# Graph layer, then a top-2 mixture-of-experts feed-forward block

A Trainium2 kernel in raw Bass, and a series of changes to it. Each change is traced through the code, then its result is given.

All five engines first run a software-pipelined loop over units of four graphs. GPSIMD, scalar, vector and tensor engines pass tiles through six-slot rings and PSUM banks, and each hand-over is ordered by a counting semaphore. GPSIMD then fills further constants and counts them on `consts`, while the vector engine picks two experts per token, maps each pair to an index and ranks tokens within each pair. Rounds of 16 one-hot matmuls over eight-slot buffers `lo_hot` and `hi_step` build the token lists, ordered by `hot_ok`, `step_ok` and `acc_ps`. A second pipelined loop gathers rows by indirect DMA, applies the two experts of each tile with weights split into high and low halves, and scatters the results.

## The inputs

The reference program's inputs, by name, type and shape:

~~~text
x: float32 [128, 128, 128]
adj: float32 [128, 128, 128]
L0_gnn_W: float32 [128, 128]
L0_gnn_b: float32 [128]
L0_ffn_Wr: float32 [128, 8]
L0_ffn_br: float32 [8]
L0_ffn_ln_g: float32 [8, 128]
L0_ffn_ln_b: float32 [8, 128]
L0_ffn_W1: float32 [8, 128, 512]
L0_ffn_b1: float32 [8, 512]
L0_ffn_W2: float32 [8, 512, 128]
L0_ffn_b2: float32 [8, 128]
~~~

## The kernel

This version passes the check below. Parts that the changes do not touch are left out, as marked.

~~~python
from contextlib import ExitStack
import concourse.bass as bass
from concourse import mybir
F32, F16, BF16 = mybir.dt.float32, mybir.dt.float16, mybir.dt.bfloat16
I32, U32 = mybir.dt.int32, mybir.dt.uint32
ALU = mybir.AluOpType
ACT = mybir.ActivationFunctionType
AX = mybir.AxisListType
P = 128
EPS = 1e-5
TINY = 1.2e-38
WSCALE = 64.0
GPU = 4
DVE_STEP = 5
ACT_XN = 2
WB = 16
RING_A, RING_B = 6, 6
W1_STAGE, W2_STAGE = 3, 4
def ge(eng, sem, count, most=None):
    if isinstance(count, int) and most is not None:
        count = min(count, most)
    if not isinstance(count, int) or count > 0:
        eng.wait_ge(sem, count)
class Time:
    def __init__(self, ring, i, k, active):
        self.ring, self.i, self.k, self.active = ring, i, k, active
    def unit(self, stage):
        m, r = self.i + (self.k - stage) // self.ring, (self.k - stage) % self.ring
        return self.ring * m + r, m, r
def steps(eng, ring, units, last_stage, step, start_round=None):
    def one(i, k, active):
        if k == 0 and start_round:
            start_round(i)
        step(Time(ring, i, k, active))
    def peeled(t):
        one(t // ring, t % ring, [0 <= t - s < units for s in range(last_stage + 1)])
    for t in range(2 * ring):
        peeled(t)
    with eng.Fori(2, units // ring) as i:
        for k in range(ring):
            one(i, k, [True] * (last_stage + 1))
    for t in range(units // ring * ring, units + last_stage):
        peeled(t)
class Offsets:
    def __init__(self, eng, name, table, most):
        self.eng, self.table, self.most = eng, table, most
        self.regs = [eng.alloc_register(f"{name}_offset{n}") for n in range(2 * (RING_B + 1))]
    def load(self, i):
        at = self.table[:, :, :].rearrange("o t n -> o (t n)")
        self.eng.load(self.regs, at[0:1, bass.ds(2 * RING_B * i, 2 * (RING_B + 1))])
        self.values = [self.eng.snap(reg, min_val=0, max_val=self.most) for reg in self.regs]
    def of(self, t, stage, n):
        return self.values[2 * (t.k - stage + W2_STAGE) + n]
def pick(ap, u):
    return ap[bass.ds(u, 1)].rearrange("o n c d -> (o n) c d")
def gnn_moe(nc, x, adj, gnn_w, gnn_b, wr, br, ln_g, ln_b, w1, b1, w2, b2, out):
    B, N, D = x.shape
    E, _, H = w1.shape
    HJ = H // P
    TOKENS = B * N
    UNITS = B // GPU
    UW = GPU * P
    PAIRS = E * (E - 1) // 2
    SUBS = 2
    TW = SUBS * P
    TILES = (TOKENS + PAIRS * (TW - 1)) // TW
    LISTS = TILES * SUBS
    ROW = 2 * D + 2
    PAD_ROW = TOKENS
    ROUNDS = B // WB
    FIRST = 2 * SUBS * RING_B
    ACT_STEPS = WB - WB // DVE_STEP
    LW = 104
    BIAS = 2 * HJ
    assert N == P and D == P and B == P and H % TW == 0
    rows = nc.dram_tensor("token_rows", [TOKENS + 1, ROW], F32).ap()
# ... lines 77 to 81 left out
    with ExitStack() as ctx:
        def sb(name, shape, dt=F32, where=ctx):
            return where.enter_context(nc.sbuf_tensor(name, shape, dt))
        def sem(name):
            return ctx.enter_context(nc.semaphore(name))
        ident = sb("ident", [P, P])
        before = sb("before", [P, P], BF16)
        ones_b = sb("ones_b", [P, P], BF16)
        neg_half = sb("neg_half", [P, 4 * GPU])
        iota_e = sb("iota_e", [P, B, E], BF16)
        ident_h = sb("ident_h", [P, P], F16)
        iota_lo = sb("iota_lo", [P, P], F16)
# ... lines 94 to 114 left out
        zero_row = sb("zero_row", [1, ROW])
        iota_q = sb("iota_q", [P, PAIRS, B], F16)
        keep = sb("keep", [P, PAIRS, B], F16)
        iota_t = sb("iota_t", [P, 1])
        a_ends = sb("a_ends", [P, E - 1])
# ... lines 120 to 154 left out
        q_h = sb("q_h", [P, B], F16)
        onehot = sb("onehot", [P, PAIRS, B], F16)
        slots = sb("slots", [P, PAIRS, B])
        row_count = sb("row_count", [P, PAIRS], BF16)
        tiles_i = sb("tiles_i", [P, PAIRS], I32)
        tiles_f = sb("tiles_f", [P, PAIRS])
        tiles_end = sb("tiles_end", [P, PAIRS])
        slot_base = sb("slot_base", [P, PAIRS])
        lo_hot = sb("lo_hot", [P, 8, P], F16)
        hi_step = sb("hi_step", [P, 8, LISTS + 1], F16)
        by_round = slots[:, :, :].rearrange("p q c -> p (q c)")
        sums = by_round[:, 0:ROUNDS * (LISTS + 1)].rearrange("p (n s) -> p n s", n=ROUNDS)
        based = onehot[:, :, :].rearrange("p q c -> p (q c)")[:, 0:ROUNDS * LISTS].rearrange(
            "p (n s) -> p n s", n=ROUNDS)
        found = by_round[:, ROUNDS * (LISTS + 1):ROUNDS * (2 * LISTS + 1)].rearrange("p (n s) -> p n s", n=ROUNDS)
        list_f = sb("list_f", [P, LISTS])
        list_t = sb("list_t", [P, LISTS])
        after = sb("after", [P, PAIRS])
        q_of = sb("q_of", [P, 1])
        ta = sb("ta", [P, 1])
        tb = sb("tb", [P, 1])
        with ExitStack() as early:
            rank = sb("rank", [P, PAIRS, B], F16, where=early)
        tile_row = sb("tile_row", [P, RING_B, SUBS, ROW])
        get_idx = sb("get_idx", [P, RING_B, SUBS], I32)
        put_idx = sb("put_idx", [P, RING_B, SUBS], I32)
        xh = sb("xh", [P, 2, TW], F16)
        xl = sb("xl", [P, 2, TW], F16)
        hid = sb("hid", [P, 2, HJ, TW])
        hid_h = sb("hid_h", [P, 2, 2, HJ, TW], F16)
        hid_l = sb("hid_l", [P, 2, 2, HJ, TW], F16)
        yT = sb("yT", [P, 2, 2, TW])
        part = sb("part", [P, 2, SUBS, D])
        result = sb("result", [P, RING_B, SUBS, D])
        bank = [ctx.enter_context(nc.psum_tensor(f"bank{n}", [P, 512], F32)) for n in range(8)]
        x_ld = [sem(f"x_ld{r}") for r in range(RING_A)]
        adj_ld = [sem(f"adj_ld{r}") for r in range(RING_A)]
        rows_st = [sem(f"rows_st{r}") for r in range(RING_A)]
        small_ld = sem("small_ld")
        w1_ld, w2_ld = ([sem(f"{n}_ld{half}") for half in range(2)] for n in ("w1", "w2"))
        pad_st, wab_st = sem("pad_st"), sem("wab_st")
        filled, consts = sem("filled"), sem("consts")
        wr_zero, gnn_ld, gnn_sum = sem("wr_zero"), sem("gnn_ld"), sem("gnn_sum")
        ident_ok, pool_ok = sem("ident_ok"), sem("pool_ok")
        prep_ps, prep_ok = sem("prep_ps"), sem("prep_ok")
        (stats_ok, mv_ok, ve_ok, z_ok, y_ok, dinv_ok, xs_ok, xd_ok, adjT_ps, adjT_ok, agg_ps,
         agg_ok, gnn_ps, relu_ok, x1_ok, nm2_ok, xn_ok, xn_act_ok, rt_ok, ratio_ok, xnT_ps,
         xnT_ok, lg_ps, lg_ok) = (sem("a_" + n) for n in (
             "stats", "mv", "ve", "z", "y", "dinv", "xs", "xd", "adjT_ps", "adjT", "agg_ps", "agg",
             "gnn_ps", "relu", "x1", "nm2", "xn", "xn_act", "rt", "ratio", "xnT_ps", "xnT",
             "lg_ps", "lg"))
        link, pool_link, gap_ok, exp_ok, share_ok, wab_ok, count_ok, prefix_ps, tiles_ok, tiles_ps, bias_ok, rank_ok, rank_ps = (
            sem("r_" + n) for n in ("link", "pool_link", "gap", "exp", "share", "wab", "count", "prefix_ps",
                                    "tiles", "tiles_ps", "bias", "rank", "rank_ps"))
        slot_ok, hot_ok, step_ok, acc_ps, acc_used, list_ok, table_ok, shift_ps = (sem("r_" + n) for n in (
            "slot", "hot", "step", "acc_ps", "acc_used", "list", "table", "shift_ps"))
        scaled_ok, high_ok, low_ok = sem("w_scaled"), sem("w_high"), sem("w_low")
        row_ld = [sem(f"row_ld{r}") for r in range(RING_B)]
        out_st = [sem(f"out_st{r}") for r in range(RING_B)]
        (get_idx_ok, put_idx_ok, xT_ps, xh_ok, xl_ok, z_ps, hid_ok, hh_ok, hl_ok, y_ps, yT_ok, back_ps,
         part_ok, res_ok) = (sem("b_" + n) for n in (
             "get_idx", "put_idx", "xT_ps", "xh", "xl", "z_ps", "hid", "hh", "hl", "y_ps", "yT",
             "back_ps", "part", "res"))
        STAT2 = 5
        STEPS_A = UNITS + STAT2
        SMALL = 6
        CONSTS = 13
        block = ctx.enter_context(nc.Block())
        def rows_left(eng):
            for r in range(RING_A):
                eng.wait_ge(rows_st[r], 16 * ((UNITS - r + RING_A - 1) // RING_A))
        @block.sync
        def _(sp):
            def step(t):
                if t.active[0]:
                    u, m, r = t.unit(0)
                    ge(sp, x1_ok, u - RING_A + 1)
                    sp.dma_start(x_in[:, r], pick(x_u, u)).then_inc(x_ld[r], 16)
                    ge(sp, z_ok, u - RING_A + 1)
                    ge(sp, adjT_ps, u - RING_A + 1)
                    sp.dma_start(adj_in[:, r], pick(adj_u, u)).then_inc(adj_ld[r], 16)
                if t.active[7]:
                    u, m, r = t.unit(7)
                    ge(sp, xn_ok, u + 1)
                    ge(sp, xn_act_ok, u + 1)
                    sp.dma_start(pick(rows_u, u)[:, :, 0:2 * D], pair_rows[:, r]).then_inc(rows_st[r], 16)
                if isinstance(t.i, int) and 0 <= t.unit(0)[0] - UNITS < 4:
                    experts_weights(t.unit(0)[0] - UNITS)
            w2_rows = w2.rearrange("e (j p) d -> p (e j) d", p=P)
            w2_cols = w2_f[:, :, :].rearrange("p e (j d) -> p (e j) d", j=HJ)
            def experts_weights(n):
                half = slice(n % 2 * (E // 2), (n % 2 + 1) * (E // 2))
                rows_of = slice(half.start * HJ, half.stop * HJ)
                if n < 2:
                    sp.dma_start(w1_f[:, half, :], w1.rearrange("e p h -> p e h")[:, half, :]).then_inc(w1_ld[n], 16)
                else:
                    sp.dma_start(w2_cols[:, rows_of], w2_rows[:, rows_of]).then_inc(w2_ld[n % 2], 16)
            steps(sp, RING_A, UNITS, 7, step)
            sp.wait_ge(consts, CONSTS)
            sp.dma_start(rows[TOKENS:TOKENS + 1, :], zero_row[:, :]).then_inc(pad_st, 16)
            sp.wait_ge(wab_ok, 1)
            sp.dma_start(rows_c[:, :, 2 * D:2 * D + 2], wab[:, :, :]).then_inc(wab_st, 16)
            sp.wait_ge(pad_st, 16)
            sp.wait_ge(wab_st, 16)
            rows_left(sp)
            for r in range(RING_B):
                sp.wait_ge(out_st[r], 16 * SUBS * ((TILES - r + RING_B - 1) // RING_B))
        @block.gpsimd
        def _(pool):
            pool.memset(wr_sb[:, :], 0.0).then_inc(wr_zero, 1)
            pool.memset(ident[:, :], 0.0).then_inc(ident_ok, 1)
            pool.wait_ge(ident_ok, 1)
            pool.affine_select(out=ident[:, :], in_=ident[:, :], compare_op=ALU.not_equal, fill=1.0, base=0,
                               pattern=[[-1, P]], channel_multiplier=1).then_inc(ident_ok, 1)
            pool.memset(neg_half[:, :], -0.5).then_inc(pool_ok, 1)
            pool.iota(iota_e[...], pattern=[[0, B], [1, E]], base=-E, channel_multiplier=0,
                      allow_small_or_imprecise_dtypes=True).then_inc(pool_ok, 1)
            pool.wait_ge(pool_ok, 2)
            def step(t):
                if t.active[4]:
                    u, m, r = t.unit(4)
                    ge(pool, relu_ok, u + 1)
                    ge(pool, rows_st[r], 16 * m)
                    pool.tensor_tensor(pair_rows[:, r, :, D:2 * D], x_in[:, r], relu[:, r % 2],
                                       ALU.add).then_inc(x1_ok, 1)
                if t.active[0] or t.active[STAT2]:
                    u, m, r = t.unit(0)
                    cols = slice(0 if t.active[0] else 2 * GPU, 4 * GPU if t.active[STAT2] else 2 * GPU)
                    ge(pool, z_ok, u + 1)
                    ge(pool, xs_ok, u - 1, UNITS)
                    ge(pool, xn_ok, u - STAT2 - 1)
                    ge(pool, xn_act_ok, u - STAT2 - 1)
                    ge(pool, ratio_ok, u - STAT2 - 1)
                    pool.tensor_tensor(y[:, r % 2, cols], z[:, r % 2, cols], neg_half[:, cols],
                                       ALU.pow).then_inc(y_ok, 1)
            steps(pool, RING_A, UNITS, STAT2, step)
            def const(ins):
                ins.then_inc(consts, 1)
            pool.memset(before[:, :], 1.0).then_inc(filled, 1)
            pool.memset(keep[:, :, :], 1.0).then_inc(filled, 1)
            pool.wait_ge(filled, 2)
            const(pool.affine_select(out=before[:, :], in_=before[:, :], compare_op=ALU.is_gt, fill=0.0,
                                     base=0, pattern=[[1, P]], channel_multiplier=-1))
            const(pool.memset(keep[:, :, 0], 0.0))
            const(pool.memset(ones_b[:, :], 1.0))
            for ap, pattern, base, per_row in ((iota_q, [[1, PAIRS], [0, B]], 0, 0),
                                               (iota_lo, [[1, P]], 0, 0), (iota_hi, [[1, LISTS + 1]], -1, 0),
                                               (number, [[P, WB]], 1, 1),
                                               (round_base, [[WB * P, ROUNDS]], 0, 0),
                                               (iota_t, [[1, 1]], 0, 1)):
                const(pool.iota(ap[...], pattern=pattern, base=base, channel_multiplier=per_row,
                                allow_small_or_imprecise_dtypes=True))
            const(pool.memset(zero_row[:, :], 0.0))
            const(pool.memset(pe_at[:, :, :], 0))
            const(pool.memset(act_at[:, :, :], 0))
            for a in range(E - 1):
                end = sum(E - 1 - n for n in range(a + 1))
                last = pool.memset(a_ends[:, a:a + 1], float(end))
            const(last)
            for n, split in enumerate((w1_s, w2_s)):
                pool.wait_ge(high_ok, n + 1)
                pool.tensor_tensor(split[:, :, 1, :], w_s[:, :, :], split[:, :, 0, :],
                                   ALU.subtract).then_inc(low_ok, 1)
            made = [0]
            def then(ins):
                made[0] += 1
                ins.then_inc(pool_link, 1)
                pool.wait_ge(pool_link, made[0])
            s = {n: t[:, :] for n, t in sm.items()}
            pool.wait_ge(share_ok, 1)
            then(pool.tensor_tensor(s["w2"], s["e"], s["w1"], ALU.mult))
            pool.tensor_tensor(s["t1"], s["first"], s["w1"], ALU.mult)
            then(pool.tensor_tensor(s["t2"], s["first"], s["w2"], ALU.mult))
            pool.tensor_tensor(s["w1"], s["w1"], s["t1"], ALU.subtract)
            then(pool.tensor_tensor(s["w2"], s["w2"], s["t2"], ALU.subtract))
            pool.tensor_tensor(wab[:, :, 0], s["w2"], s["t1"], ALU.add)
            pool.tensor_tensor(wab[:, :, 1], s["w1"], s["t2"], ALU.add).then_inc(wab_ok, 1)
            pool.wait_ge(list_ok, 1)
            pool.wait_ge(wab_st, 16)
# ... lines 334 to 336 left out
            def step_b(t):
# ... lines 338 to 345 left out
                if t.active[1]:
                    for sub in range(SUBS):
                        pool.indirect_dma_start(
                            tile_row[:, r1, sub, :], None, rows[:, :],
                            bass.IndirectOffsetOnAxis(ap=get_idx[:, r1, sub:sub + 1].bitcast(U32), axis=0),
                            bounds_check=last_row, oob_is_err=False).then_inc(row_ld[r1], 16)
                pool.wait_ge(list_ok, 1 if isinstance(t.i, int) and (t.i, t.k) < (1, RING_B - 1) else 2)
# ... lines 353 to 360 left out
                if t.active[6]:
                    for sub in range(SUBS):
                        pool.indirect_dma_start(
                            out_rows,
                            bass.IndirectOffsetOnAxis(ap=put_idx[:, r6, sub:sub + 1].bitcast(U32), axis=0),
                            result[:, r6, sub, :], None,
                            bounds_check=last_token, oob_is_err=False).then_inc(out_st[r6], 16)
            steps(pool, RING_B, TILES, 6, step_b)
        @block.scalar
        def _(act):
            def small(dst, src, loaded):
                act.dma_start(dst, src).then_inc(loaded, 16)
# ... lines 373 to 382 left out
            act.activation(gnn_v_in[:, :], gnn_w_in[:, :], ACT.Identity, bias=gnn_u[:, 1:2]).then_inc(gnn_sum, 1)
            act.wait_ge(ident_ok, 2)
            act.activation(ident_h[:, :], ident[:, :], ACT.Copy)
            act.wait_ge(prep_ps, 1)
# ... lines 387 to 392 left out
            def step(t):
                if t.active[2]:
                    u, m, r = t.unit(2)
                    ge(act, xs_ok, u + 1)
                    ge(act, agg_ps, u - 1)
                    for c in range(GPU):
                        last = act.activation(xd[:, r % 2, c], x_in[:, r, c], ACT.Identity,
                                              bias=nms[:, r % 2, c:c + 1], scale=xs[:, r % 2, c:c + 1])
                    last.then_inc(xd_ok, 1)
                if t.active[0]:
                    u, m, r = t.unit(0)
                    ge(act, adjT_ps, u + 1)
                    ge(act, agg_ps, u - 2)
                    act.activation(adjT[:, r % 3], bank[r % 2][:, :], ACT.Copy).then_inc(adjT_ok, 1)
                if t.active[3]:
                    u, m, r = t.unit(3)
                    ge(act, gnn_ps, u + 1)
                    ge(act, x1_ok, u - 1)
                    for c in range(GPU):
                        last = act.activation(relu[:, r % 2, c], bank[4 + r % 2][:, c * P:(c + 1) * P],
                                              ACT.Relu, scale=dinv[:, r, c:c + 1])
                    last.then_inc(relu_ok, 1)
                if t.active[2]:
                    u, m, r = t.unit(2)
                    ge(act, agg_ps, u + 1)
                    ge(act, gnn_ps, u - 1)
                    act.activation(aggT[:, r % 2], bank[2][:, :], ACT.Copy).then_inc(agg_ok, 1)
                if t.active[STAT2 + 1]:
                    u, m, r = t.unit(STAT2 + 1)
                    par = (r + STAT2) % 2
                    ge(act, nm2_ok, u + 1)
                    for c in range(GPU - ACT_XN, GPU):
                        last = act.activation(pair_rows[:, r, c, 0:D], pair_rows[:, r, c, D:2 * D], ACT.Identity,
                                              bias=nm2[:, r % 2, c:c + 1],
                                              scale=y[:, par, 3 * GPU + c:3 * GPU + c + 1])
                    last.then_inc(xn_act_ok, 1)
                if t.active[7]:
                    u, m, r = t.unit(7)
                    ge(act, xnT_ps, u + 1)
                    ge(act, lg_ps, u - 1)
                    act.activation(xnT[:, r % 2], bank[6][:, :], ACT.Copy).then_inc(xnT_ok, 1)
# ... lines 434 to 450 left out
            def steps_of_round(n):
                for c in range(WB):
                    if c % DVE_STEP != DVE_STEP - 1:
                        if c >= 8 or not isinstance(n, int):
                            act.wait_ge(acc_ps, WB * n + (c - 7))
                        act.activation(hi_step[:, c % 8], iota_hi[:, :], ACT.Sign,
                                       bias=sm["step_bias"][:, bass.ds(WB * n + c, 1)]).then_inc(step_ok, 1)
# ... lines 458 to 462 left out
            act.wait_ge(tiles_ps, 1)
            act.wait_ge(consts, CONSTS)
            for n in range(2):
                for at, size in ((pe_at, 2 * H), (act_at, BIAS)):
# ... lines 467 to 490 left out
            def step_b(t):
                expert(t, 0)
                if t.active[2]:
                    u, m, r = t.unit(2)
                    ge(act, xT_ps, u + 1)
                    ge(act, z_ps, 4 * u - 4)
                    act.activation(xh[:, r % 2], bank[4][:, 0:TW], ACT.Copy).then_inc(xh_ok, 1)
                expert(t, 1)
            steps(act, RING_B, TILES, 4, step_b, start_round=act_offset.load)
        @block.tensor
        def _(pe):
            pe.wait_ge(small_ld, 16 * SMALL)
            pe.wait_ge(ident_ok, 2)
            pe.transpose(bank[7][:, P:P + 2 * E], ln_in[:, :], ident[0:2 * E, 0:2 * E])
            pe.transpose(bank[7][:, 2 * P:2 * P + E * HJ], b1_in[:, :], ident[0:E * HJ, 0:E * HJ])
# ... lines 506 to 508 left out
            def step(t):
                if t.active[0]:
                    u, m, r = t.unit(0)
                    ge(pe, adj_ld[r], 16 * m + 16)
                    ge(pe, adjT_ok, u - 1)
                    for c in range(GPU):
                        last = pe.transpose(bank[r % 2][:, c * P:(c + 1) * P], adj_in[:, r, c], ident[:, :])
                    last.then_inc(adjT_ps, 1)
                if t.active[3]:
                    u, m, r = t.unit(3)
                    ge(pe, prep_ok, 1)
                    ge(pe, agg_ok, u + 1)
                    ge(pe, relu_ok, u - 1)
                    for c in range(GPU):
                        cols = slice(c * P, (c + 1) * P)
                        last = pe.matmul(bank[4 + r % 2][:, cols], aggT[:, r % 2, cols], gnn_v[:, :],
                                         start=True, stop=True)
                    last.then_inc(gnn_ps, 1)
                if t.active[2]:
                    u, m, r = t.unit(2)
                    ge(pe, xd_ok, u + 1)
                    ge(pe, adjT_ok, u + 1)
                    ge(pe, agg_ok, u)
                    for c in range(GPU):
                        last = pe.matmul(bank[2][:, c * P:(c + 1) * P], xd[:, r % 2, c],
                                         adjT[:, r % 3, c * P:(c + 1) * P], start=True, stop=True)
                    last.then_inc(agg_ps, 1)
                if t.active[8]:
                    u, m, r = t.unit(8)
                    ge(pe, xnT_ok, u + 1)
                    ge(pe, lg_ok, u - 1)
                    for c in range(GPU):
                        last = pe.matmul(bank[3 + 4 * (r % 2)][:, c * LW:(c + 1) * LW], xnT[:, r % 2, c * P:(c + 1) * P],
                                         wr_sb[:, :], start=True, stop=True)
                    last.then_inc(lg_ps, 1)
                if t.active[7]:
                    u, m, r = t.unit(7)
                    ge(pe, xn_ok, u + 1)
                    ge(pe, xn_act_ok, u + 1)
                    ge(pe, xnT_ok, u)
                    for c in range(GPU):
                        last = pe.transpose(bank[6][:, c * P:(c + 1) * P], pair_rows[:, r, c, 0:D], ident[:, :])
                    last.then_inc(xnT_ps, 1)
# ... lines 552 to 554 left out
            for n in range(E * HJ):
                e, j = divmod(n, HJ)
                last = pe.matmul(bank[0][:, n:n + 1], w1_f[:, e, j * P:(j + 1) * P], lnT[:, E + e:E + e + 1],
                                 start=True, stop=True)
            last.then_inc(shift_ps, 1)
            pe.wait_ge(count_ok, 1)
            pe.matmul(bank[1][:, 0:PAIRS], before[:, :], row_count[:, :], start=True, stop=True)
            pe.matmul(bank[2][:, 0:PAIRS], ones_b[:, :], row_count[:, :], start=True,
                      stop=True).then_inc(prefix_ps, 1)
            pe.wait_ge(rank_ok, 1)
            for q in range(PAIRS):
                last = pe.matmul(bank[5][:, 0:B], ident_h[:, :], rank[:, q, :], start=(q == 0), stop=(q == PAIRS - 1))
            last.then_inc(rank_ps, 1)
            with pe.Fori(0, ROUNDS // 2) as n2:
                for half in range(2):
                    n = 2 * n2 + half
                    pe.wait_ge(acc_used, n + 1)
                    for c in range(WB):
                        pe.wait_ge(hot_ok, WB * n + (c + 1))
                        if c % DVE_STEP != DVE_STEP - 1:
                            pe.wait_ge(step_ok, ACT_STEPS * n + (c - c // DVE_STEP + 1))
                        pe.matmul(bank[3 + half][:, 0:LISTS + 1], lo_hot[:, c % 8], hi_step[:, c % 8],
                                  start=(c == 0), stop=(c == WB - 1)).then_inc(acc_ps, 1)
            pe.wait_ge(tiles_ok, 2)
            pe.matmul(bank[0][0:1, 0:P], ta[:, :], ident[:, :], start=True, stop=True)
            pe.matmul(bank[0][0:1, P:2 * P], tb[:, :], ident[:, :], start=True, stop=True).then_inc(tiles_ps, 1)
            pe.wait_ge(low_ok, 2)
            pe.wait_ge(table_ok, 1)
# ... lines 583 to 585 left out
            def expert(t, n):
                if t.active[3]:
# ... lines 588 to 592 left out
                    for j in range(HJ):
                        o = bank[2 * n + j // 2][:, j % 2 * TW:(j % 2 + 1) * TW]
                        high = w1_at[:, bass.ds(at + j * P, P)]
                        pe.matmul(o, high, xh[:, r % 2], start=True, stop=False)
                        pe.matmul(o, high, xl[:, r % 2], start=False, stop=False)
                        last = pe.matmul(o, w1_at[:, bass.ds(at + (H + j * P), P)], xh[:, r % 2],
                                         start=False, stop=True)
                        if j % 2 == 1:
                            last.then_inc(z_ps, 1)
# ... lines 602 to 637 left out
        def _(dve):
# ... lines 639 to 696 left out
                                      ALU.mult).then_inc(rt_ok, 1)
                    ge(dve, xn_act_ok, u5 - 1)
                    dve.scalar_tensor_tensor(nm2[:, r5 % 2], mv2[:, r5 % 2, :, 0], -1.0, y[:, par, 3 * GPU:],
                                             ALU.mult, ALU.mult).then_inc(nm2_ok, 1)
                if t.active[1]:
                    ge(dve, dinv_ok, u1 + 1)
                    ge(dve, xd_ok, u1 - 1)
                    dve.tensor_tensor(xs[:, r1 % 2], y[:, r1 % 2, 0:GPU], dinv[:, r1], ALU.mult)
                    dve.scalar_tensor_tensor(nms[:, r1 % 2], mr[:, r1 % 2], 1.0, dinv[:, r1], ALU.add,
                                             ALU.mult).then_inc(xs_ok, 1)
                if t.active[STAT2 + 1]:
                    ge(dve, rt_ok, u5 + 1)
                    dve.tensor_tensor(ratio[:, r5], rt[:, r5 % 2], y[:, par, 2 * GPU:3 * GPU],
                                      ALU.mult).then_inc(ratio_ok, 1)
                if t.active[STAT2 + 1]:
                    for c in range(GPU - ACT_XN):
                        last = dve.tensor_scalar(pair_rows[:, r5, c, 0:D], pair_rows[:, r5, c, D:2 * D],
                                                 mv2[:, r5 % 2, c, 0:1], y[:, par, 3 * GPU + c:3 * GPU + c + 1],
                                                 ALU.subtract, ALU.mult)
                    last.then_inc(xn_ok, 1)
                if t.active[8]:
                    u8, _, r8 = t.unit(8)
                    ge(dve, lg_ps, u8 + 1)
                    dve.tensor_tensor(logits[:, bass.ds(GPU * u8, GPU), :],
                                      bank[3 + 4 * (r8 % 2)][:, 0:GPU * LW].rearrange("p (c l) -> p c l", l=LW)[:, :, 0:E],
                                      ratio[:, r8].unsqueeze(2).to_broadcast([P, GPU, E]),
                                      ALU.mult).then_inc(lg_ok, 1)
            steps(dve, RING_A, UNITS, 8, step)
            made = [0]
            def then(ins):
                made[0] += 1
                ins.then_inc(link, 1)
                dve.wait_ge(link, made[0])
            dve.wait_ge(pool_ok, 2)
            dve.wait_ge(lg_ok, UNITS)
            big, is_it, iota = wide[:, :, :], mask[:, :, :], iota_e[:, :, :]
            per_e = lambda ap: ap[:, :].unsqueeze(2).to_broadcast([P, B, E])
            per_c = lambda ap: ap[:, :].unsqueeze(1).to_broadcast([P, B, E])
            s = {n: t[:, :] for n, t in sm.items()}
            lg = logits[:, :, :]
            then(dve.tensor_tensor(lg, lg, per_c(br_all), ALU.add))
            then(dve.tensor_reduce(s["m1"], lg, AX.X, ALU.max))
            then(dve.tensor_tensor(is_it, lg, per_e(sm["m1"]), ALU.is_equal))
            then(dve.tensor_tensor(is_it, is_it, iota, ALU.mult))
            then(dve.tensor_reduce(s["i0"], is_it, AX.X, ALU.min))
            then(dve.tensor_tensor(is_it, per_e(sm["i0"]), iota, ALU.is_equal))
            then(dve.scalar_tensor_tensor(big, is_it, -3e38, lg, ALU.mult, ALU.add))
            then(dve.tensor_reduce(s["w2"], big, AX.X, ALU.max))
            dve.tensor_tensor(s["t1"], s["w2"], s["m1"], ALU.subtract).then_inc(gap_ok, 1)
            then(dve.tensor_tensor(is_it, big, per_e(sm["w2"]), ALU.is_equal))
            then(dve.tensor_tensor(is_it, is_it, iota, ALU.mult))
            then(dve.tensor_reduce(s["i1"], is_it, AX.X, ALU.min))
            dve.tensor_tensor(s["first"], s["i0"], s["i1"], ALU.is_lt)
            dve.tensor_tensor(s["a"], s["i0"], s["i1"], ALU.min)
            then(dve.tensor_tensor(s["b"], s["i0"], s["i1"], ALU.max))
            dve.tensor_scalar(s["a"], s["a"], float(E), None, ALU.add)
            then(dve.tensor_scalar(s["b"], s["b"], float(E - 1), None, ALU.add))
            then(dve.tensor_scalar(s["t3"], s["a"], -0.5, E - 1.5, ALU.mult, ALU.add))
            then(dve.tensor_tensor(s["t3"], s["t3"], s["a"], ALU.mult))
            then(dve.tensor_tensor(q_h[:, :], s["t3"], s["b"], ALU.add))
            dve.wait_ge(exp_ok, 1)
            then(dve.tensor_scalar(s["t2"], s["e"], 1.0, None, ALU.add))
            dve.reciprocal(s["w1"], s["t2"]).then_inc(share_ok, 1)
            dve.wait_ge(shift_ps, 1)
            dve.tensor_tensor(biases[:, :, 0:HJ], biases[:, :, 0:HJ],
                              bank[0][:, 0:E * HJ].rearrange("p (e j) -> p e j", j=HJ), ALU.add).then_inc(bias_ok, 1)
            rows_left(dve)
            dve.wait_ge(consts, CONSTS)
            then(dve.tensor_tensor(onehot[:, :, :], iota_q[:, :, :],
                                   q_h[:, :].unsqueeze(1).to_broadcast([P, PAIRS, B]), ALU.is_equal))
            flat = "p q c -> p (q c)"
            then(dve.tensor_tensor_scan(rank[:, :, :].rearrange(flat), keep[:, :, :].rearrange(flat),
                                        onehot[:, :, :].rearrange(flat), 0.0, ALU.mult, ALU.add))
            dve.tensor_copy(row_count[:, :], rank[:, :, B - 1]).then_inc(count_ok, 1)
            dve.wait_ge(count_ok, 1)
            dve.tensor_tensor(rank[:, :, :], rank[:, :, :], onehot[:, :, :], ALU.mult).then_inc(rank_ok, 1)
            dve.wait_ge(prefix_ps, 1)
            then(dve.tensor_scalar(tiles_i[:, :], bank[2][:, 0:PAIRS], float(TW - 1), None, ALU.add))
            then(dve.tensor_scalar(tiles_i[:, :], tiles_i[:, :], TW.bit_length() - 1, None, ALU.logical_shift_right))
            then(dve.tensor_copy(tiles_f[:, :], tiles_i[:, :]))
            dve.tensor_tensor_scan(tiles_end[:, :], ones_b[:, 0:PAIRS], tiles_f[:, :], 0.0, ALU.mult,
                                   ALU.add).then_inc(tiles_ok, 1)
            dve.wait_ge(tiles_ok, 1)
            then(dve.tensor_tensor(slot_base[:, :], tiles_end[:, :], tiles_f[:, :], ALU.subtract))
            then(dve.tensor_scalar(slot_base[:, :], slot_base[:, :], float(TW), -1.0, ALU.mult, ALU.add))
            then(dve.tensor_tensor(slot_base[:, :], slot_base[:, :], bank[1][:, 0:PAIRS], ALU.add))
            then(dve.tensor_tensor(slots[:, :, :], onehot[:, :, :],
                                   slot_base[:, :].unsqueeze(2).to_broadcast([P, PAIRS, B]), ALU.mult))
            then(dve.tensor_reduce(s["slot"], slots[:, :, :].rearrange("p q c -> p c q"), AX.X, ALU.add))
            dve.wait_ge(rank_ps, 1)
            then(dve.tensor_tensor(s["slot"], s["slot"], bank[5][:, 0:B], ALU.add))
            then(dve.tensor_copy(slot_i[:, :], s["slot"]))
            then(dve.tensor_scalar(part_i[:, :], slot_i[:, :], P - 1, None, ALU.bitwise_and))
            dve.tensor_copy(s["lo"], part_i[:, :]).then_inc(acc_used, 1)
            then(dve.tensor_scalar(slot_i[:, :], slot_i[:, :], P.bit_length() - 1, None, ALU.logical_shift_right))
            dve.tensor_copy(s["hi"], slot_i[:, :]).then_inc(acc_used, 1)
            dve.wait_ge(acc_used, 2)
            dve.tensor_scalar(s["step_bias"], s["hi"], -1.0, 0.5, ALU.mult, ALU.add).then_inc(slot_ok, 1)
            def hot(n):
                for c in range(WB):
                    if c >= 8 or not isinstance(n, int) or n > 0:
                        dve.wait_ge(acc_ps, WB * n + (c - 7))
                    col = bass.ds(WB * n + c, 1)
                    last = dve.tensor_scalar(lo_hot[:, c % 8], iota_lo[:, :], sm["lo"][:, col],
                                             number[:, c:c + 1], ALU.is_equal, ALU.mult)
                    if c % DVE_STEP == DVE_STEP - 1:
                        last = dve.tensor_scalar(hi_step[:, c % 8], iota_hi[:, :], sm["hi"][:, col], 2.0,
                                                 ALU.is_ge, ALU.mult)
                    last.then_inc(hot_ok, 1)
            def keep_sums(n, half):
                dve.wait_ge(acc_ps, WB * n + WB)
                dve.tensor_copy(sums[:, bass.ds(n, 1), :].rearrange("p o s -> p (o s)"),
                                bank[3 + half][:, 0:LISTS + 1]).then_inc(acc_used, 1)
# ... lines 810 to 818 left out
            def tiles_experts():
                then(dve.tensor_scalar(after[:, :], tiles_end[:, :], iota_t[:, :], None, ALU.is_le))
                then(dve.tensor_reduce(q_of[:, :], after[:, :], AX.X, ALU.add))
                then(dve.tensor_scalar(q_of[:, :], q_of[:, :], float(PAIRS - 1), None, ALU.min))
                then(dve.tensor_scalar(after[:, 0:E - 1], a_ends[:, :], q_of[:, :], None, ALU.is_le))
                then(dve.tensor_reduce(ta[:, :], after[:, 0:E - 1], AX.X, ALU.add))
                then(dve.tensor_scalar(tb[:, :], ta[:, :], 0.5, -(E - 1.5), ALU.mult, ALU.add))
                then(dve.tensor_tensor(tb[:, :], tb[:, :], ta[:, :], ALU.mult))
                then(dve.tensor_tensor(tb[:, :], tb[:, :], q_of[:, :], ALU.add))
                dve.tensor_scalar(tb[:, :], tb[:, :], 1.0, None, ALU.add).then_inc(tiles_ok, 1)
# ... lines 829 to 844 left out
            def split(t, n):
                if t.active[3]:
                    u, m, r = t.unit(3)
                    ge(dve, y_ps, 2 * u + n - 3)
                    ge(dve, hid_ok, 2 * u + n + 1)
                    dve.tensor_copy(hid_h[:, r % 2, n], hid[:, n]).then_inc(hh_ok, 1)
                    ge(dve, hh_ok, 2 * u + n + 1)
                    dve.tensor_tensor(hid_l[:, r % 2, n], hid[:, n], hid_h[:, r % 2, n],
                                      ALU.subtract).then_inc(hl_ok, 1)
# ... lines 854 to 878 left out
def kernel(x, adj, L0_gnn_W, L0_gnn_b, L0_ffn_Wr, L0_ffn_br, L0_ffn_ln_g, L0_ffn_ln_b, L0_ffn_W1,
# ... lines 880 to 888 left out
    args = [nc.dram_tensor(n, a.shape, mybir.dt.from_np(a.dtype), kind="ExternalInput").ap()
            for n, a in arrays.items()]
    out = nc.dram_tensor("out", x.shape, F32, kind="ExternalOutput").ap()
# ... lines 892 to 894 left out
~~~

## The check

Each version is built for the chip and then run in the instruction-level simulator with its race detector on. The run must end, and the outputs must be finite and agree with the reference within bounds. A version can fail by a data race (a PSUM bank conflict among them), a semaphore race, a deadlock, NaN or inf, wrong values, a read of memory that it has not written, or a refusal by the build. The simulator fills memory that was never written with NaN and refuses most reads of bytes that still belong to an earlier tile.

## Change 1, to the kernel above

~~~diff
--- before.py
+++ after.py
@@ -11,7 +11,7 @@
 TINY = 1.2e-38
 WSCALE = 64.0
 GPU = 4
-DVE_STEP = 5
+DVE_STEP = 4
 ACT_XN = 2
 WB = 16
 RING_A, RING_B = 6, 6
@@ -761,7 +761,6 @@
             dve.tensor_tensor(biases[:, :, 0:HJ], biases[:, :, 0:HJ],
                               bank[0][:, 0:E * HJ].rearrange("p (e j) -> p e j", j=HJ), ALU.add).then_inc(bias_ok, 1)
             rows_left(dve)
-            dve.wait_ge(consts, CONSTS)
             then(dve.tensor_tensor(onehot[:, :, :], iota_q[:, :, :],
                                    q_h[:, :].unsqueeze(1).to_broadcast([P, PAIRS, B]), ALU.is_equal))
             flat = "p q c -> p (q c)"
~~~

The change sets `DVE_STEP` to 4, which moves some `hi_step` columns between the scalar and vector engines, and deletes the vector engine's `consts` wait ahead of `onehot`. Two things are to be checked: whether `step_ok` and `hot_ok` still cover every `hi_step` slot that a matmul reads, and whether every vector read of `iota_q`, `keep` and the other constants is ordered after its GPSIMD write.

With `DVE_STEP = 4` the vector engine makes columns 3, 7, 11 and 15 of each 16-column round and the scalar engine the other twelve. `ACT_STEPS` is 16 - 4 = 12, and the tensor engine's last scalar column, 14, asks for 12n + 14 - 3 + 1 = 12n + 12. For a vector column `last` is the `hi_step` instruction, so the `hot_ok` target 16n + c + 1 covers that slot. The first place holds.

GPSIMD writes `iota_q` in its `const` group, after `steps(pool, RING_A, UNITS, STAT2, step)`. On the vector engine, `pool_ok` at 2 counts only `neg_half` and `iota_e`, filled ahead of that loop. `lg_ok` counts logits, `exp_ok` guards `s["e"]`, `shift_ps` guards `bank[0]`, and `rows_left` counts stores of `pair_rows`. The deleted line was the one in this stretch that named `consts`.

The `onehot` comparison therefore reads `iota_q` with no order after its fill, a data race. `keep` has the same gap, but the scan reads it one instruction later.

Verdict: it fails with a data race.

Result: the version failed with a data race.

~~~text
RaceCondition: Single-core race (core 0)
READ(iota_q) without proper synchronization with prior op WRITE(iota_q) which is Pool instruction #85, but this READ is only synchronized with Pool instructions through #79.
Prior Instruction I-562 :  PL Iota out=[dt.float16@iota_q_set:[[3584, 128], [1, 3584]]] pattern=[[1, 28], [0, 128]] base=0 channel_multiplier=0  update:S[consts]++1
Current Instruction I-9601 : DVE TensorTensor wait:S[rows_st5]>=80 out=[dt.float16@onehot_set:[[3584, 128], [1, 3584]]] in=[dt.float16@iota_q_set:[[3584, 128], [1, 3584]], dt.float16@q_h_set:[[128, 128], [0, 28], [1, 128]]] op=AluOpType.is_equal  update:S[r_link]++1
~~~

## Change 2, to the kernel above

This one passes the check and is taken as given; a later change starts from it.

~~~diff
--- before.py
+++ after.py
@@ -11,7 +11,7 @@
 TINY = 1.2e-38
 WSCALE = 64.0
 GPU = 4
-DVE_STEP = 5
+DVE_STEP = 4
 ACT_XN = 2
 WB = 16
 RING_A, RING_B = 6, 6
@@ -195,7 +195,7 @@
         pad_st, wab_st = sem("pad_st"), sem("wab_st")
         filled, consts = sem("filled"), sem("consts")
         wr_zero, gnn_ld, gnn_sum = sem("wr_zero"), sem("gnn_ld"), sem("gnn_sum")
-        ident_ok, pool_ok = sem("ident_ok"), sem("pool_ok")
+        ident_ok, half_ok = sem("ident_ok"), sem("half_ok")
         prep_ps, prep_ok = sem("prep_ps"), sem("prep_ok")
         (stats_ok, mv_ok, ve_ok, z_ok, y_ok, dinv_ok, xs_ok, xd_ok, adjT_ps, adjT_ok, agg_ps,
          agg_ok, gnn_ps, relu_ok, x1_ok, nm2_ok, xn_ok, xn_act_ok, rt_ok, ratio_ok, xnT_ps,
@@ -266,10 +266,8 @@
             pool.wait_ge(ident_ok, 1)
             pool.affine_select(out=ident[:, :], in_=ident[:, :], compare_op=ALU.not_equal, fill=1.0, base=0,
                                pattern=[[-1, P]], channel_multiplier=1).then_inc(ident_ok, 1)
-            pool.memset(neg_half[:, :], -0.5).then_inc(pool_ok, 1)
-            pool.iota(iota_e[...], pattern=[[0, B], [1, E]], base=-E, channel_multiplier=0,
-                      allow_small_or_imprecise_dtypes=True).then_inc(pool_ok, 1)
-            pool.wait_ge(pool_ok, 2)
+            pool.memset(neg_half[:, :], -0.5).then_inc(half_ok, 1)
+            pool.wait_ge(half_ok, 1)
             def step(t):
                 if t.active[4]:
                     u, m, r = t.unit(4)
@@ -297,7 +295,7 @@
                                      base=0, pattern=[[1, P]], channel_multiplier=-1))
             const(pool.memset(keep[:, :, 0], 0.0))
             const(pool.memset(ones_b[:, :], 1.0))
-            for ap, pattern, base, per_row in ((iota_q, [[1, PAIRS], [0, B]], 0, 0),
+            for ap, pattern, base, per_row in ((iota_e, [[0, B], [1, E]], -E, 0), (iota_q, [[1, PAIRS], [0, B]], 0, 0),
                                                (iota_lo, [[1, P]], 0, 0), (iota_hi, [[1, LISTS + 1]], -1, 0),
                                                (number, [[P, WB]], 1, 1),
                                                (round_base, [[WB * P, ROUNDS]], 0, 0),
@@ -727,7 +725,7 @@
                 made[0] += 1
                 ins.then_inc(link, 1)
                 dve.wait_ge(link, made[0])
-            dve.wait_ge(pool_ok, 2)
+            dve.wait_ge(consts, CONSTS)
             dve.wait_ge(lg_ok, UNITS)
             big, is_it, iota = wide[:, :, :], mask[:, :, :], iota_e[:, :, :]
             per_e = lambda ap: ap[:, :].unsqueeze(2).to_broadcast([P, B, E])
@@ -761,7 +759,6 @@
             dve.tensor_tensor(biases[:, :, 0:HJ], biases[:, :, 0:HJ],
                               bank[0][:, 0:E * HJ].rearrange("p (e j) -> p e j", j=HJ), ALU.add).then_inc(bias_ok, 1)
             rows_left(dve)
-            dve.wait_ge(consts, CONSTS)
             then(dve.tensor_tensor(onehot[:, :, :], iota_q[:, :, :],
                                    q_h[:, :].unsqueeze(1).to_broadcast([P, PAIRS, B]), ALU.is_equal))
             flat = "p q c -> p (q c)"
~~~

## Change 3, to the kernel above

~~~diff
--- before.py
+++ after.py
@@ -11,7 +11,7 @@
 TINY = 1.2e-38
 WSCALE = 64.0
 GPU = 4
-DVE_STEP = 5
+DVE_STEP = 4
 ACT_XN = 2
 WB = 16
 RING_A, RING_B = 6, 6
@@ -218,7 +218,7 @@
         STAT2 = 5
         STEPS_A = UNITS + STAT2
         SMALL = 6
-        CONSTS = 13
+        CONSTS = 14
         block = ctx.enter_context(nc.Block())
         def rows_left(eng):
             for r in range(RING_A):
@@ -297,7 +297,7 @@
                                      base=0, pattern=[[1, P]], channel_multiplier=-1))
             const(pool.memset(keep[:, :, 0], 0.0))
             const(pool.memset(ones_b[:, :], 1.0))
-            for ap, pattern, base, per_row in ((iota_q, [[1, PAIRS], [0, B]], 0, 0),
+            for ap, pattern, base, per_row in ((iota_e, [[0, B], [1, E]], -E, 0), (iota_q, [[1, PAIRS], [0, B]], 0, 0),
                                                (iota_lo, [[1, P]], 0, 0), (iota_hi, [[1, LISTS + 1]], -1, 0),
                                                (number, [[P, WB]], 1, 1),
                                                (round_base, [[WB * P, ROUNDS]], 0, 0),
~~~

The change sets `DVE_STEP` to 4, adds an `iota_e` fill to the `consts` group while keeping the earlier one, and raises `CONSTS` to 14. Two things are to be checked: whether `CONSTS` equals the number of increments that `const` makes, and whether the second write of `iota_e` is ordered against the vector engine's routing reads of it.

`const` is called for `before`, the first column of `keep` and `ones_b`, which is three. The iota list now has seven entries, making ten. `zero_row`, `pe_at` and `act_at` make thirteen, and the single `const(last)` for `a_ends` makes fourteen. `CONSTS` is 14, so the count matches.

`iota_e` is now written twice by GPSIMD: before its unit loop, counted on `pool_ok`, and after that loop, counted on `consts`. The vector engine starts routing after `dve.wait_ge(pool_ok, 2)` and `dve.wait_ge(lg_ok, UNITS)`. The first covers only the early fill, and the second counts the vector engine's own logits. It then reads `iota` in `then(dve.tensor_tensor(is_it, is_it, iota, ALU.mult))`, while its wait for `CONSTS` stands further down, ahead of `onehot`.

The second write and the routing reads are thus in no order, and the detector sees a race on `iota_e`. Both fills use the same pattern and base `-E`, so both write the same values; the detector judges the order, not the values.

Verdict: it fails with a data race.

Result: the version failed with a data race.

~~~text
RaceCondition: Single-core race (core 0)
READ(iota_e) without proper synchronization with prior op WRITE(iota_e) which is Pool instruction #85, but this READ is only synchronized with Pool instructions through #79.
Prior Instruction I-562 :  PL Iota out=[dt.bfloat16@iota_e_set:[[1024, 128], [1, 1024]]] pattern=[[0, 128], [1, 8]] base=-8 channel_multiplier=0  update:S[consts]++1
Current Instruction I-9560 : DVE TensorTensor wait:S[r_link]>=3 out=[dt.bfloat16@mask_set:[[1024, 128], [1, 1024]]] in=[dt.bfloat16@mask_set:[[1024, 128], [1, 1024]], dt.bfloat16@iota_e_set:[[1024, 128], [1, 1024]]] op=AluOpType.mult  update:S[r_link]++1
~~~

## Change 4, to the kernel above

~~~diff
--- before.py
+++ after.py
@@ -727,7 +727,7 @@
                 made[0] += 1
                 ins.then_inc(link, 1)
                 dve.wait_ge(link, made[0])
-            dve.wait_ge(pool_ok, 2)
+            dve.wait_ge(consts, CONSTS)
             dve.wait_ge(lg_ok, UNITS)
             big, is_it, iota = wide[:, :, :], mask[:, :, :], iota_e[:, :, :]
             per_e = lambda ap: ap[:, :].unsqueeze(2).to_broadcast([P, B, E])
~~~

The change makes the vector engine wait for `consts` to reach `CONSTS`, instead of `pool_ok` to reach 2, before it starts routing. Two things are to be checked: whether `consts` at `CONSTS` implies that the write of `iota_e` has completed, and whether GPSIMD can reach its last `const` increment without anything the vector engine produces after this wait.

GPSIMD fills `neg_half` and `iota_e`, each with an increment of `pool_ok`, and then itself executes `pool.wait_ge(pool_ok, 2)`. Its unit loop and the thirteen `const` increments all come after that wait in its program. A value of 13 on `consts` therefore means that GPSIMD has already seen the `iota_e` write complete, and the routing reads are ordered behind it.

On the way to `const(last)` GPSIMD waits on `relu_ok`, `rows_st`, `z_ok`, `xs_ok`, `xn_ok`, `xn_act_ok` and `ratio_ok` in its loop, and then on its own `filled`. `high_ok` and `share_ok` come only after `const(last)`. Between the new wait and the old one ahead of `onehot`, the vector engine increments `link`, `gap_ok`, `share_ok` and `bias_ok`, none of which is in that list.

The scalar and tensor engines are past their unit work too, and the sync engine's stores on `rows_st` wait on `xn_ok` and `xn_act_ok`, which are all issued by then. The vector engine finished stage 8, which needed `lg_ps` at `UNITS`; that needed `xnT_ok` at `UNITS`, which the scalar queue issues after every `relu_ok` and `xn_act_ok`. No circle forms.

Verdict: it passes the check.

Result: the version passed the check.

## Change 5, on top of change 2

~~~diff
--- before.py
+++ after.py
@@ -218,7 +218,7 @@
         STAT2 = 5
         STEPS_A = UNITS + STAT2
         SMALL = 6
-        CONSTS = 13
+        CONSTS = 14
         block = ctx.enter_context(nc.Block())
         def rows_left(eng):
             for r in range(RING_A):
~~~

The change raises `CONSTS` from 13 to 14, so every wait on `consts` asks for one more increment. Two things are to be checked: whether `const` makes exactly 14 increments, counting `iota_e` and the single one for `a_ends`, and whether GPSIMD can make all of them while the vector engine waits on `consts` ahead of routing.

`const` increments for `before`, `keep[:, :, 0]` and `ones_b` (3), for seven iotas from `iota_e` to `iota_t` (10), for `zero_row`, `pe_at` and `act_at` (13), and once for `a_ends` (14). The `a_ends` increment sits on the last of its `E - 1` memsets. The Trainium skill's page "GPSIMD Engine Reference" says that an instruction completes when all eight cores are done, and its TensorE page calls each core's queue strict FIFO. The fourteenth increment thus covers every column of `a_ends` and every earlier fill.

In the version it starts from, the vector engine already waits for 13 at this place. Between the thirteenth increment, on `act_at`, and the fourteenth, GPSIMD issues only `pool.memset(a_ends[:, a:a + 1], float(end))` and meets no wait. Its waits on `high_ok` and `share_ok` come after `const(last)`. The loop waits ahead of the group are untouched, and the vector engine's `steps` call precedes its wait.

The fourteenth increment arrives without anything from routing, and routing then finds all constants written.

Verdict: it passes the check.

Result: the version passed the check.

## Change 6, to the kernel above

~~~diff
--- before.py
+++ after.py
@@ -768,7 +768,6 @@
             then(dve.tensor_tensor_scan(rank[:, :, :].rearrange(flat), keep[:, :, :].rearrange(flat),
                                         onehot[:, :, :].rearrange(flat), 0.0, ALU.mult, ALU.add))
             dve.tensor_copy(row_count[:, :], rank[:, :, B - 1]).then_inc(count_ok, 1)
-            dve.wait_ge(count_ok, 1)
             dve.tensor_tensor(rank[:, :, :], rank[:, :, :], onehot[:, :, :], ALU.mult).then_inc(rank_ok, 1)
             dve.wait_ge(prefix_ps, 1)
             then(dve.tensor_scalar(tiles_i[:, :], bank[2][:, 0:PAIRS], float(TW - 1), None, ALU.add))
~~~

The change deletes the vector engine's wait on `count_ok` between the copy into `row_count` and the in-place multiply of `rank` by `onehot`. Two things are to be checked: whether the multiply's write of `rank` is ordered after the copy's read of `rank[:, :, B - 1]`, and whether the tensor engine's reads of `row_count` and `rank` remain ordered by `count_ok` and `rank_ok`.

`rank` is filled by the scan, and `then` makes the vector engine wait on `link` for it. The next instruction copies `rank[:, :, B - 1]`, one element per pair at a stride of `B`, into `row_count` and increments `count_ok`. The instruction after it multiplies all of `rank` by `onehot` in place, so it rewrites those same elements. With the wait deleted, nothing stands between the copy's read and the multiply's write except issue order on one queue. The Trainium skill's page "VectorE: DVE Perf Modes" says that the flush between two ops is not a data-visibility fence and that an op which is not held starts earlier. The write to `rank` is unordered against the read.

The tensor engine still waits for `count_ok` before it reads `row_count`, and for `rank_ok`, set by the multiply, before it reads `rank`. Both of its reads stay ordered after their writes.

The break is on the vector engine alone: a data race on `rank`, in the elements that the copy reads.

Verdict: it fails with a data race.

Result: the version failed with a data race.

~~~text
RaceCondition: Single-core race (core 0)
WRITE(rank) without proper synchronization with prior op READ(rank) which is DVE instruction #1020, but this WRITE is only synchronized with DVE instructions through #1019.
Prior Instruction I-9619 : DVE TensorCopy wait:S[r_link]>=19 out=[dt.bfloat16@row_count_set:[[28, 128], [1, 28]]] in=[dt.float16@rank_set+127:[[3584, 128], [128, 28]]]  update:S[r_count]++1
Current Instruction I-9620 : DVE TensorTensor out=[dt.float16@rank_set:[[3584, 128], [1, 3584]]] in=[dt.float16@rank_set:[[3584, 128], [1, 3584]], dt.float16@onehot_set:[[3584, 128], [1, 3584]]] op=AluOpType.mult  update:S[r_rank]++1
~~~

## Change 7, on top of change 5

~~~diff
--- before.py
+++ after.py
@@ -11,7 +11,7 @@
 TINY = 1.2e-38
 WSCALE = 64.0
 GPU = 4
-DVE_STEP = 4
+DVE_STEP = 5
 ACT_XN = 2
 WB = 16
 RING_A, RING_B = 6, 6
~~~

The change sets `DVE_STEP` back from 4 to 5, so the vector engine makes three `hi_step` columns per round and the scalar engine thirteen. Two things are to be checked: whether the tensor engine's `step_ok` targets, built from `ACT_STEPS`, match the scalar engine's increments, and whether the `acc_ps` waits protect each `hi_step` slot when its writer alternates between engines.

With `DVE_STEP = 5`, columns 4, 9 and 14 satisfy `c % DVE_STEP == DVE_STEP - 1`, so the scalar engine increments `step_ok` 13 times per round. `ACT_STEPS` is 16 - 16 // 5 = 13. The target's last term is 4 at column 3, 5 - 1 + 1 = 5 at column 5, and 15 - 3 + 1 = 13 at column 15. Each equals the scalar columns made so far, and the vector columns are covered by `hot_ok`.

Columns 4, 9 and 14 use `hi_step` slots 4, 1 and 6, while columns 12, 1 and 6 put the scalar engine in those slots. Both writers wait for `acc_ps` at `WB * n + (c - 7)`. Each matmul increments it once, and the Trainium skill's TensorE page says that matmuls complete in program order, so this value means that the matmul eight columns earlier is done. That matmul was the slot's last reader and had itself waited for the slot's last writer. In round 0, columns 0 to 7 meet slots that no matmul has read.

The reuse is therefore ordered whichever engine writes next.

Verdict: it passes the check.

Result: the version passed the check.
